# A change to a kernel

A Trainium2 kernel in raw Bass. Each change is traced through the code before it is run; then its result is given, and at the end why.

## The inputs

From the reference program:

~~~python
kernel_name = 'mk_sandwich_d1_jaxref_r8_410b5a'
~~~

The reference program's inputs, by name, type and shape:

~~~text
L0_attn_u: float32 [1, 2048, 128]
L0_attn_w_in: float32 [384, 128]
L0_attn_b_in: float32 [384]
L0_attn_conv_w: float32 [384, 3]
L0_attn_conv_b: float32 [384]
L0_attn_w1: float32 [64, 33]
L0_attn_b1: float32 [64]
L0_attn_w2: float32 [256, 64]
L0_attn_b2: float32 [256]
L0_attn_filt_bias: float32 [2, 128]
L0_attn_filt_decay: float32 [2, 128]
L0_attn_w_out: float32 [128, 128]
L0_attn_b_out: float32 [128]
L0_ffn_wq: float32 [128, 128]
L0_ffn_bq: float32 [128]
L0_ffn_wk: float32 [128, 128]
L0_ffn_bk: float32 [128]
L0_ffn_wv: float32 [128, 128]
L0_ffn_bv: float32 [128]
L0_ffn_wo: float32 [128, 128]
L0_ffn_bo: float32 [128]
L0_ffn_ln1_g: float32 [128]
L0_ffn_ln1_b: float32 [128]
L0_ffn_ln2_g: float32 [128]
L0_ffn_ln2_b: float32 [128]
L0_ffn_wr: float32 [128, 8]
L0_ffn_w1: float32 [8, 128, 512]
L0_ffn_b1: float32 [8, 512]
L0_ffn_w2: float32 [8, 512, 128]
L0_ffn_b2: float32 [8, 128]
~~~

## The kernel

This version passes the check below. Parts that the changes do not touch are left out, as marked.

~~~python
from contextlib import ExitStack
import numpy as np
import concourse.bass as bass
from concourse import mybir
ALU = mybir.AluOpType
ACT = mybir.ActivationFunctionType
# ... lines 7 to 12 stand in the diff
ORDER, EMB, HID = 2, 33, 64
FREQ = 10.0
LN_EPS = 1e-5
BANK = 512
NB = 8
# ... lines 18 to 25 left out
NH, HD = 16, 8
NE, FF = 8, 512
# ... lines 28 to 77 left out
def chain(eng, s):
    count = [0]
    def link(ins):
        count[0] += 1
        ins.then_inc(s, 1)
        eng.wait_ge(s, count[0])
    return link
class Norm:
    def __init__(self, nc, sb, sem, name):
        self.stats = sb(name + "_stats", [P, NT, 6], F32)
        self.mv = sb(name + "_mv", [P, NT, 2], F32)
        self.rstd = sb(name + "_rstd", [P, NT], F32)
# ... lines 90 to 98 stand in the diff
        dve.tensor_scalar(self.rstd[:, :], self.mv[:, :, 1], LN_EPS, None, ALU.add).then_inc(self.var_ready, 1)
    def scalar_sqrt(self, act):
        act.wait_ge(self.var_ready, 1)
        act.activation(self.rstd[:, :], self.rstd[:, :], ACT.Sqrt).then_inc(self.std_ready, 1)
    def vector_apply(self, dve, link, out, x):
# ... lines 104 to 111 left out
class Units:
    def __init__(self):
        self.who, self.base = [], {}
# ... lines 115 to 119 left out
    def taken(self, who, below):
        return sum(x in (who, "B") for x in self.who[:below])
def hyena(nc, a, x1, ident):
# ... lines 123 to 144 left out
    with ExitStack() as ctx:
        def sb(name, shape, dt=F32):
            return ctx.enter_context(nc.sbuf_tensor("hy_" + name, shape, dt))
        def sem(name):
            return ctx.enter_context(nc.semaphore("hy_" + name))
        ps = ctx.enter_context(nc.psum_tensor("hy_ps", [P, NB, BANK], F32))
# ... lines 151 to 172 left out
        w1 = sb("w1", [HID, EMB])
        w2 = sb("w2", [P, 2, HID])
        b1 = sb("b1", [HID, 1])
# ... lines 176 to 199 left out
        pe_unit = sem("pe_unit")
# ... lines 201 to 215 left out
        def taken(eng, below):
            if n := u.taken("A", below):
                eng.wait_ge(act_taken, n)
            if n := u.taken("D", below):
                eng.wait_ge(dve_taken, n)
# ... lines 221 to 224 left out
        block = ctx.enter_context(nc.Block())
# ... lines 226 to 242 left out
        def _(sp):
            for j, v in enumerate(tiles_of(a["u"])):
                sp.dma_start(x1[H1 * j:H1 * j + H1, :, :], v).then_inc(x_loaded, 16)
            sp.wait_ge(tables_loaded, 16 * len(tables))
            sp.dma_start(m_fwd[:, :, :].rearrange("p a b -> p (a b)"), a["c_fwd"]).then_inc(fwd_loaded, 16)
            sp.dma_start(m_inv[:, :, :].rearrange("p a b -> p (a b)"), a["c_inv"][0:P, :]).then_inc(inv_loaded, 16)
            sp.dma_start(m_inv_i[:, :, :].rearrange("p a b -> p (a b)"), a["c_inv"][R:R + P, :]).then_inc(inv_loaded, 16)
            for o in range(ORDER):
                taken(sp, u.number(f"h{o}_spec", 9))
                sp.dma_start(spec_re[R:P, :, :], spec_re[0:R, :, :]).then_inc(spec_copied, 16)
                sp.dma_start(spec_im[0:R, :, :], spec_im[R:P, :, :]).then_inc(spec_copied, 16)
# ... lines 254 to 273 left out
        def take_spec(o, who, take):
            half, spec = (slice(0, R), spec_re) if who == "A" else (slice(R, P), spec_im)
            for n in range(9):
                dst = spec[half, spec_blocks(n), :].rearrange("p a b -> p (a b)")
# ... lines 278 to 292 left out
        def _(pool):
# ... lines 294 to 296 left out
            pool.dma_start(w2_T[HID:HID + 1, :], a["b2"].rearrange("(o d) -> o d", o=1)).then_inc(row_loaded, 16)
# ... lines 298 to 308 left out
            for n in range(8):
                pool.wait_ge(dve_taken, u.taken("D", u.number("filt", n) + 1))
# ... lines 311 to 314 left out
        def _(act):
            for dst, src in small:
                act.dma_start(dst, src).then_inc(small_loaded, 16)
# ... lines 318 to 342 left out
        def _(dve):
# ... lines 344 to 422 left out
        def _(pe):
# ... lines 424 to 490 left out
            for i in range(NT):
                b = start_unit("proj", i)
                edges = {0: 0, NT - 1: 1}
                for k in range(3):
                    lhs = shifted(i, k)
# ... lines 496 to 503 left out
            for o in range(ORDER):
# ... lines 505 to 512 left out
                for n in range(8):
                    taken(pe, u.number(f"v{o}_spec", n + 2))
                    b = start_unit(f"v{o}_back", n)
                    for q in range(4):
                        k1 = 4 * n + q
                        parts = [(0, 0, R), (H1, R, R)] if k1 == 0 else [(k1, 0, P)]
                        for k, at, w in parts:
                            dst = b[:, P * q + at:P * q + at + w]
# ... lines 521 to 550 left out
def attention_operands(nc, a, x1, z, vs, ident, scr):
# ... lines 552 to 556 left out
    with ExitStack() as ctx:
        def sb(name, shape, dt=F32):
            return ctx.enter_context(nc.sbuf_tensor("op_" + name, shape, dt))
        def sem(name):
            return ctx.enter_context(nc.semaphore("op_" + name))
        ps = ctx.enter_context(nc.psum_tensor("op_ps", [P, NB, BANK], F32))
        zn = sb("zn", [P, NT, D])
        h_T = sb("h_T", [P, L])
        w = {n: sb("w" + n, [P, D]) for n in "qkv"}
        bias = {n: sb("bias_" + n, [P, 1]) for n in "qk"}
# ... lines 567 to 573 left out
        loaded = sem("loaded")
        chain_d = sem("chain")
        pe_unit = sem("pe_unit")
        taken = sem("taken")
        zn_ready = sem("zn_ready")
        ones_ready = sem("ones_ready")
        full_ready = sem("full_ready")
# ... lines 581 to 586 left out
        loads = [(w[n][:, :], a["w" + n]) for n in "qkv"]
# ... lines 588 to 591 left out
        block = ctx.enter_context(nc.Block())
        @block.sync
        def _(sp):
            for dst, src in loads:
                sp.dma_start(dst, src).then_inc(loaded, 16)
            for m, n in enumerate("qk"):
                for i, s in enumerate((part1_ready, part2_ready, part3_ready)):
                    sp.wait_ge(s, m + 1)
                    sp.dma_start(scr[n][:, i, :, :], parts[n][i][:, :]).then_inc(stored, 16)
            sp.wait_ge(stored, 96)
        @block.gpsimd
        def _(pool):
            pool.memset(vs[:, :, :, HD:HD + 1], 1.0).then_inc(ones_ready, 1)
        @block.scalar
        def _(act):
            norm_1.scalar_sqrt(act)
            norm_2.scalar_sqrt(act)
            for m, n in enumerate("qk"):
                act.wait_ge(full_ready, m + 1)
                act.activation(parts[n][0][:, :], full[n][:, :], ACT.Copy).then_inc(part1_ready, 1)
                act.wait_ge(rest1_ready, m + 1)
                act.activation(parts[n][1][:, :], full[n][:, :], ACT.Copy).then_inc(part2_ready, 1)
        @block.vector
        def _(dve):
# ... lines 616 to 623 left out
                dve.tensor_scalar(h_T[:, BANK * n:BANK * n + BANK], bank("h_T", n), g1[:, 0:1], be1[:, 0:1],
                                  ALU.mult, ALU.add).then_inc(taken, 1)
            for m, name in enumerate("qk"):
                scale = HD ** -0.5 if name == "q" else 1.0
# ... lines 628 to 649 left out
        def _(pe):
            pe.wait_ge(zn_ready, 1)
            for n in range(4):
                for i in range(4):
                    ins = pe.transpose(bank("h_T", n)[:, P * i:P * i + P], zn[:, 4 * n + i, :], ident[:, :])
                ins.then_inc(pe_unit, 1)
            pe.wait_ge(loaded, 16 * len(loads))
            for name in "qk":
                for n in range(4):
                    pe.wait_ge(taken, n + 1 if name == "q" else 4)
                    pe.matmul(bank(name, n), w[name][:, :], h_T[:, BANK * n:BANK * n + BANK], start=True, stop=True)\
                      .then_inc(pe_unit, 1)
            for n in range(4):
                pe.wait_ge(taken, u.number("v", n) - NB + 1)
                for i in range(4):
                    m = 4 * n + i
                    ins = pe.matmul(bank("v", n)[:, P * i:P * i + P], h_T[:, P * m:P * m + P], w["v"][:, :],
                                    start=True, stop=True)
                ins.then_inc(pe_unit, 1)
PARTS = 3
# ... lines 670 to 672 left out
G = 3
AHEAD = NT + 4
CHUNK = L // BANK
N_STEP = NH * NT
def attention(nc, vs, ident, scr):
    loops = (NH - 1) // G
    assert loops * G == NH - 1
    body = G * NT
    with ExitStack() as ctx:
        def sb(name, shape, dt=F32):
            return ctx.enter_context(nc.sbuf_tensor("at_" + name, shape, dt))
        def sem(name):
            return ctx.enter_context(nc.semaphore("at_" + name))
# ... lines 686 to 718 left out
        block = ctx.enter_context(nc.Block())
        @block.sync
        def _(sp):
            def load(h, b):
                q = scr["q"][bass.ds(h, 1)].rearrange("o a e t -> (o a e) t")
                sp.dma_start(q_op[b][0:ROWS, :],
                             q.rearrange("(o r) t -> o r t", o=1).to_broadcast([PARTS, PARTS * HD, L]))\
                  .then_inc(op_loaded[b], 16)
                for c in range(PARTS):
                    k = scr["k"][bass.ds(h, 1), c:c + 1].rearrange("o a e t -> (o a e) t")
                    sp.dma_start(k_op[b][PARTS * HD * c:PARTS * HD * (c + 1), :],
                                 k.rearrange("(o e) t -> o e t", o=1).to_broadcast([PARTS, HD, L]))\
                      .then_inc(op_loaded[b], 16)
            def neg_rows(h, b):
                sp.wait_ge(neg_T_ready, h + 1)
                sp.dma_start(q_op[b][MROW:MROW + PARTS, :], neg_T[:, :]).then_inc(row_loaded, 16)
            def store(h, b):
                sp.wait_ge(o_taken, h + 2)
# ... lines 737 to 739 left out
            def head(h, r, load_next):
                neg_rows(h + 1, (r + 1) % G)
                sp.wait_ge(score_ready, (h + 1) * (2 * NT))
                if load_next:
                    load(h + G, r)
                elif h == NH - G:
                    sp.nop().then_inc(op_loaded[NH % G], 16 * N_LOAD)
                store(h, r)
            sp.wait_ge(zeroed, 1)
# ... lines 749 to 757 left out
            for b in range(G):
                sp.wait_ge(o_stored[b], 16 * CHUNK * (1 + len(range(b, NH, G))))
        @block.gpsimd
        def _(pool):
            link = chain(pool, pool_chain)
            for b in range(G):
                link(pool.memset(q_op[b][:, :].bitcast(F32), 0.0))
                link(pool.memset(k_op[b][:, :].bitcast(F32), 0.0))
                link(pool.memset(k_op[b][MROW:MROW + PARTS, :], 1.0))
                link(pool.memset(v_op[b][:, :, :], 0.0))
            link(pool.memset(neg_parts[:, :], 0.0))
            link(pool.tensor_copy(ident_b[:, :], ident[:, :]))
            pool.nop().then_inc(zeroed, 1)
            for h in range(G):
                pool.tensor_copy(v_op[h][:, :, 0:HD + 1], vs[:, h, :, :]).then_inc(v_ready, 1)
            with pool.Fori(0, loops - 1) as it:
                for r in range(G):
                    pool.wait_ge(pv_done, it * body + (FREE_PROB + (r + 1) * NT))
                    pool.tensor_copy(v_op[r][:, :, 0:HD + 1], vs[:, bass.ds(it * G + (G + r), 1), :, :]
                                     .rearrange("p o i e -> p (o i) e")).then_inc(v_ready, 1)
            pool.wait_ge(pv_done, FREE_PROB + (NH - G) * NT)
            pool.tensor_copy(v_op[(NH - 1) % G][:, :, 0:HD + 1], vs[:, NH - 1, :, :]).then_inc(v_ready, 1)
        @block.scalar
        def _(act):
# ... lines 782 to 788 left out
            def take_neg(h, first=False):
# ... lines 790 to 792 left out
                act.activation(neg_T[:, :], ps_t[0:PARTS * NT, 0:P], ACT.Copy).then_inc(neg_T_ready, 1)
            def take_out(h, it, r):
                act.wait_ge(pv_done, h * NT + (FREE_PROB + NT))
                act.wait_ge(o_stored[r], it * (16 * CHUNK) + 16 * CHUNK)
                act.activation(o_out[r][:, :], ps_o[:, :], ACT.Copy).then_inc(o_taken, 1)
            act.nop().then_inc(exp_done, FREE_SCORE)
            act.nop().then_inc(o_taken, 1)
            for b in range(G):
                act.nop().then_inc(o_stored[b], 16 * CHUNK)
# ... lines 802 to 814 left out
        def _(dve):
            def maxima(t, n):
                for c in range(CHUNK):
                    dve.wait_ge(max_mm, t * CHUNK + (c + 1))
                    dve.tensor_reduce(maxes[:, n % NT, c:c + 1], ps_m[:, (n * CHUNK + c) % 3, :], AX.X, ALU.max)\
                       .then_inc(max_done, 1)
            def negate(h, first=False):
                dve.wait_ge(max_done, h * (NT * CHUNK) + (FREE_MAX + NT * CHUNK))
# ... lines 823 to 826 left out
                part = [neg_parts[:, NT * i:NT * (i + 1)] for i in range(PARTS)]
                dve.tensor_copy(part[0], neg[:, :]).then_inc(neg_chain, 1)
                dve.wait_ge(neg_chain, h * 4 + 2)
                dve.tensor_tensor(neg[:, :], neg[:, :], part[0], ALU.subtract).then_inc(neg_chain, 1)
                dve.wait_ge(neg_chain, h * 4 + 3)
                dve.tensor_copy(part[1], neg[:, :]).then_inc(neg_chain, 1)
# ... lines 833 to 835 left out
            dve.nop().then_inc(max_done, FREE_MAX)
# ... lines 837 to 848 left out
        def _(pe):
            def scores(s, n, halves=range(2)):
                b, k = n // NT % G, n % NT
                for half in halves:
                    pe.wait_ge(exp_done, s * 2 + (half + 1))
                    for c in range(2):
                        at = BANK * (2 * half + c)
# ... lines 856 to 858 left out
            def max_scores(t, n, it, banks=range(CHUNK)):
                b, i = n // NT % G, n % NT
                if i == 0 and banks[0] == 0:
                    pe.wait_ge(op_loaded[b], (it + n // NT // G + 1) * (16 * N_LOAD))
                for c in banks:
                    pe.wait_ge(max_done, t * CHUNK + (c + 1))
                    pe.matmul(ps_m[:, (n * CHUNK + c) % 3, :], q_op[b][0:MROW, P * i:P * (i + 1)],
                              k_op[b][0:MROW, BANK * c:BANK * (c + 1)], start=True, stop=True).then_inc(max_mm, 1)
# ... lines 867 to 870 left out
            def outputs(s, n, h):
                b, k = n // NT % G, n % NT
                if k == 0:
                    pe.wait_ge(v_ready, h + 1)
                    pe.wait_ge(o_taken, h + 1)
                pe.wait_ge(exp_done, s * 2 + (FREE_SCORE + 2))
                for j in range(CHUNK):
                    ins = pe.matmul(ps_o[32 * j:32 * j + 32, :], v_op[b][:, k, :],
                                    prob[n % 3][:, BANK * j:BANK * (j + 1)], start=(k == 0), stop=(k == NT - 1))
                ins.then_inc(pv_done, 1)
            pe.nop().then_inc(pv_done, FREE_PROB)
# ... lines 882 to 887 left out
            with pe.Fori(0, loops) as it:
                for q in range(body):
                    n = q + 1
                    if n % NT == 0:
                        pe.wait_ge(row_loaded, it * (16 * G) + (n // NT + 1) * 16)
# ... lines 893 to 898 left out
                    max_scores(it * body + m, m, it, [1])
                    if turned:
                        pe.wait_ge(neg_T_ready, it * G + (q // NT + 2))
                    scores(it * body + n, n, [1])
                    max_scores(it * body + m, m, it, [2, 3])
                    outputs(it * body + q, q, it * G + q // NT)
            for s in range(loops * body + 1, N_STEP):
# ... lines 906 to 912 stand in the diff
        def sem(name):
            return ctx.enter_context(nc.semaphore("ao_" + name))
        ps = ctx.enter_context(nc.psum_tensor("ao_ps", [P, NB, BANK], F32))
        o_T = sb("o_T", [P, L])
        sums = sb("sums", [P, L])
        wo = sb("wo", [P, D])
        bo = sb("bo", [P, D])
        g2 = sb("g2", [P, 1])
        be2 = sb("be2", [P, 1])
        zn = sb("zn2", [P, NT, D])
        norm_3 = Norm(nc, sb, sem, "norm_3")
        loaded = sem("loaded")
        heads_loaded = sem("heads_loaded")
        chain_d = sem("chain")
# ... lines 927 to 933 stand in the diff
        block = ctx.enter_context(nc.Block())
        @block.sync
        def _(sp):
            sp.dma_start(sums[:, :], scr["o"][:, HD:HD + 1, :].to_broadcast([NH, HD, L])).then_inc(heads_loaded, 16)
# ... lines 938 to 946 stand in the diff
            dve.wait_ge(loaded, 16 * len(loads))
            dve.tensor_tensor(z[:, :, :], z[:, :, :],
                              bo[:, :].rearrange("p (o d) -> p o d", o=1).to_broadcast([P, NT, D]), ALU.add)
            dve.wait_ge(heads_loaded, 32)
            for n in range(4):
                c = slice(BANK * n, BANK * n + BANK)
                link(dve.reciprocal(sums[:, c], sums[:, c]))
                dve.tensor_tensor(o_T[:, c], o_T[:, c], sums[:, c], ALU.mult).then_inc(o_ready, 1)
            for n in range(4):
                dve.wait_ge(pe_unit, n + 1)
                ins = dve.tensor_tensor(z[:, 4 * n:4 * n + 4, :], ps[:, n, :].rearrange("p (i d) -> p i d", d=D),
                                        z[:, 4 * n:4 * n + 4, :], ALU.add)
            link(ins)
            norm_3.vector_stats(dve, link, z)
            norm_3.vector_apply(dve, link, zn, z).then_inc(zn_ready, 1)
# ... lines 962 to 968 stand in the diff
                pe.wait_ge(o_ready, n + 1)
                if n == 0:
                    pe.wait_ge(loaded, 16 * len(loads))
                for i in range(4):
                    m = 4 * n + i
                    ins = pe.matmul(ps[:, n, P * i:P * i + P], o_T[:, P * m:P * m + P], wo[:, :], start=True, stop=True)
                ins.then_inc(pe_unit, 1)
            pe.wait_ge(zn_ready, 1)
            for n in range(4):
                for i in range(4):
# ... lines 979 to 988 stand in the diff
        def sem(name):
            return ctx.enter_context(nc.semaphore("ex_" + name))
# ... lines 991 to 999 stand in the diff
        b2 = sb("b2_rows", [NE, D])
        wr = sb("wr", [P, NE])
        order = sb("order", [P, 3, P])
        ones = sb("ones_p", [P, P])
        rank = sb("rank", [P, NE])
        logits = sb("logits", [P, NT, NE])
        masked = sb("masked", [P, NT, NE])
        probs = sb("probs", [P, NT, NE])
        cand = sb("cand", [P, NT, NE])
        peak = sb("peak", [P, NT])
        chosen = sb("chosen", [P, NT, 2, NE])
        upto = [sb(f"upto{b}", [P, NT, 2 * NE]) for b in range(2)]
        before = sb("before_tile", [P, NT, 2 * NE])
        kept = sb("kept", [P, NT, 2, NE])
        part = sb("part", [P, NT, 2, NE])
# ... lines 1015 to 1028 stand in the diff
        b1_e_ready = sem("b1_e_ready")
        logits_mm = sem("logits_mm")
        shifted_ready = sem("shifted_ready")
        exp_ready = sem("router_exp_ready")
# ... lines 1033 to 1071 stand in the diff
            link(pool.memset(ones[:, :], 1.0))
# ... lines 1073 to 1082 stand in the diff
            def bias_of(e, b):
                act.activation(b1_e[b][:, :], b1_T[:, bass.ds(e * FT, FT)], ACT.Copy).then_inc(b1_e_ready, 1)
                act.wait_ge(b1_e_ready, e + 1)
            def hidden(s, n, e):
                b = n // CHUNK % 2
                if n % CHUNK == 0:
                    bias_of(e, b)
                for f in range(FT):
# ... lines 1091 to 1104 stand in the diff
        def _(dve):
            link = chain(dve, chain_d)
            wide = lambda v: v.rearrange("p (i o) -> p i o", o=1).to_broadcast([P, NT, NE])
            rank_b = rank[:, :].rearrange("p (o e) -> p o e", o=1).to_broadcast([P, NT, NE])
            def choose(values, w):
                link(dve.tensor_reduce(peak[:, :], values[:, :, :], AX.X, ALU.max))
                link(dve.tensor_tensor(cand[:, :, :], values[:, :, :], wide(peak[:, :]), ALU.is_ge))
# ... lines 1112 to 1117 left out
            dve.tensor_tensor(cand[:, :, :], logits[:, :, :], wide(peak[:, :]), ALU.subtract).then_inc(shifted_ready, 1)
            dve.wait_ge(exp_ready, 1)
# ... lines 1120 to 1134 left out
            dve.tensor_tensor(before[:, :, :], now, chosen[:, :, :, :].rearrange("p i w e -> p i (w e)"),
                              ALU.subtract).then_inc(counts_ready, 1)
# ... lines 1137 to 1140 left out
            for w in range(2):
                ins = dve.tensor_tensor(part[:, :, w, :], kept[:, :, w, :], probs[:, :, :], ALU.mult)
            link(ins)
            link(dve.tensor_reduce(share[:, :, :].rearrange("p i w -> p (i w)"),
                                   part[:, :, :, :].rearrange("p i w e -> p (i w) e"), AX.X, ALU.add))
            link(dve.tensor_tensor(total[:, :], share[:, :, 0], share[:, :, 1], ALU.add))
            link(dve.tensor_scalar(total[:, :], total[:, :], float(np.finfo(np.float32).eps), None, ALU.max))
# ... lines 1148 to 1212 stand in the diff
            last = upto[(NT.bit_length() - 2) % 2][:, NT - 1:NT, :]
            cnt = ps_r[:, 0, 0:NT * w]
            pe.matmul(cnt, order[:, 0, :], last.to_broadcast([P, NT, w]), start=True, stop=False)
            pe.matmul(cnt, order[:, 1, :], before[:, :, :], start=False, stop=False)
            pe.matmul(cnt.rearrange("p (i w) -> p i w", w=w)[:, :, NE:w], ones[:, :],
# ... lines 1218 to 1250 stand in the diff
            vs = att.enter_context(nc.sbuf_tensor("vs", [P, NH, NT, HD + 1], F32))
# ... lines 1252 to 1259 stand in the diff
    from concourse import mybir as _mybir
    from concourse.bass_utils import run_bass_kernel_spmd as _run
    nc = _bacc.Bacc("TRN2", target_bir_lowering=False, num_devices=1)
    arrays, a = {}, {"attn": {}, "ffn": {}, "const": {}}
    named = [(k, _np.ascontiguousarray(v)) for k, v in inputs.items()] + list(shape_constants().items())
# ... lines 1265 to 1274 left out
~~~

## The check

Each version is built for the chip and then run in the instruction-level simulator with its race detector on. The run must end, and the outputs must be finite and agree with the reference within bounds. A version can fail by a data race, a semaphore race, a deadlock, NaN or inf, wrong values, a read of memory that it has not written, or a refusal by the build. The simulator fills memory that was never written with NaN and refuses most reads of bytes that still belong to an earlier tile.

## Change 1, to the kernel above

~~~diff
--- before.py
+++ after.py
@@ -7,6 +7,7 @@
 AX = mybir.AxisListType
 F32 = mybir.dt.float32
 BF16 = mybir.dt.bfloat16
+F32R = mybir.dt.float32r
 P = 128
 L, D = 2048, 128
 NT = L // P
@@ -90,9 +91,13 @@
         self.var_ready = sem(name + "_var_ready")
         self.std_ready = sem(name + "_std_ready")
     def vector_stats(self, dve, link, x):
-        for i in range(NT):
+        link(self.vector_stats_of(dve, x, range(NT)))
+        self.vector_var(dve, link)
+    def vector_stats_of(self, dve, x, tiles):
+        for i in tiles:
             ins = dve.bn_stats(self.stats[:, i, :], x[:, i, :])
-        link(ins)
+        return ins
+    def vector_var(self, dve, link):
         for i in range(NT):
             ins = dve.bn_aggr(self.mv[:, i, :], self.stats[:, i, :])
         link(ins)
@@ -906,7 +911,7 @@
                 scores(s, s)
                 outputs(s - 1, s - 1, NH - 1)
             outputs(N_STEP - 1, N_STEP - 1, NH - 1)
-def attention_output(nc, a, z, h_T, ident, scr):
+def attention_output(nc, a, z, h_T, h_part, ew, ident, scr):
     with ExitStack() as ctx:
         def sb(name, shape, dt=F32):
             return ctx.enter_context(nc.sbuf_tensor("ao_" + name, shape, dt))
@@ -927,7 +932,10 @@
         o_ready = sem("o_ready")
         pe_unit = sem("pe_unit")
         zn_ready = sem("zn2_ready")
-        taken = sem("taken")
+        hi_ready = sem("hi_ready")
+        full_ready = sem("full_ready")
+        w_loaded = [sem(f"w_loaded{b}") for b in range(2)]
+        w_hi_ready = sem("w_hi_ready")
         col = lambda v: v.rearrange("(p o) -> p o", o=1)
         loads = [(wo[:, :], a["wo"]), (bo[:, :], bcast_rows(a["bo"], P)), (g2[:, :], col(a["ln2_g"])),
                  (be2[:, :], col(a["ln2_b"]))]
@@ -938,9 +946,23 @@
             sp.dma_start(o_T[:, :], scr["o"][:, 0:HD, :]).then_inc(heads_loaded, 16)
             for dst, src in loads:
                 sp.dma_start(dst, src).then_inc(loaded, 16)
+            for e in range(2):
+                ew.load(sp, a, e, e, w_loaded[e])
+        @block.gpsimd
+        def _(pool):
+            for e in range(2):
+                pool.wait_ge(w_hi_ready, e + 1)
+                ew.pool_lo(pool, e)
         @block.scalar
         def _(act):
+            for e in range(2):
+                act.wait_ge(w_loaded[e], 32)
+                ew.scalar_hi(act, e).then_inc(w_hi_ready, 1)
             norm_3.scalar_sqrt(act)
+            for n in range(4):
+                act.wait_ge(pe_unit, 4 + n + 1)
+                act.activation(h_part["hi"][:, BANK * n:BANK * n + BANK], ps[:, 4 + n, :], ACT.Identity,
+                               bias=be2[:, 0:1], scale=g2[:, 0:1]).then_inc(hi_ready, 1)
         @block.vector
         def _(dve):
             link = chain(dve, chain_d)
@@ -962,7 +984,12 @@
             for n in range(4):
                 dve.wait_ge(pe_unit, 4 + n + 1)
                 dve.tensor_scalar(h_T[:, BANK * n:BANK * n + BANK], ps[:, 4 + n, :], g2[:, 0:1], be2[:, 0:1],
-                                  ALU.mult, ALU.add).then_inc(taken, 1)
+                                  ALU.mult, ALU.add).then_inc(full_ready, 1)
+            for n in range(4):
+                c = slice(BANK * n, BANK * n + BANK)
+                dve.wait_ge(full_ready, n + 1)
+                dve.wait_ge(hi_ready, n + 1)
+                dve.tensor_tensor(h_part["lo"][:, c], h_T[:, c], h_part["hi"][:, c].bitcast(F32), ALU.subtract)
         @block.tensor
         def _(pe):
             for n in range(4):
@@ -979,10 +1006,32 @@
                     ins = pe.transpose(ps[:, 4 + n, P * i:P * i + P], zn[:, 4 * n + i, :], ident[:, :])
                 ins.then_inc(pe_unit, 1)
 FT = FF // P
-def experts(nc, a, x1, z, h_T, ident, out):
+W_PARTS = ("hi", "lo")
+class ExpertWeights:
+    def __init__(self, nc, ctx):
+        def sb(name, shape, dt=F32):
+            return ctx.enter_context(nc.sbuf_tensor("ew_" + name, shape, dt))
+        self.w1 = [sb(f"w1_{b}", [P, FF]) for b in range(2)]
+        self.w2 = [sb(f"w2_{b}", [P, FT, D]) for b in range(2)]
+        self.w1_part = [{p: sb(f"w1_{p}{b}", [P, FF], F32R) for p in W_PARTS} for b in range(2)]
+        self.w2_part = [{p: sb(f"w2_{p}{b}", [P, FT, D], F32R) for p in W_PARTS} for b in range(2)]
+    def load(self, sp, a, e, b, loaded):
+        w1 = a["w1"][bass.ds(e, 1)].rearrange("o p f -> (o p) f")
+        w2 = a["w2"].rearrange("e (f p) d -> e p f d", p=P)[bass.ds(e, 1)].rearrange("o p f d -> (o p) f d")
+        sp.dma_start(self.w1[b][:, :], w1).then_inc(loaded, 16)
+        sp.dma_start(self.w2[b][:, :, :], w2).then_inc(loaded, 16)
+    def scalar_hi(self, act, b):
+        act.activation(self.w1_part[b]["hi"][:, :], self.w1[b][:, :], ACT.Copy)
+        return act.activation(self.w2_part[b]["hi"][:, :, :], self.w2[b][:, :, :], ACT.Copy)
+    def pool_lo(self, pool, b):
+        pool.tensor_tensor(self.w1_part[b]["lo"][:, :], self.w1[b][:, :], self.w1_part[b]["hi"][:, :].bitcast(F32),
+                           ALU.subtract)
+        return pool.tensor_tensor(self.w2_part[b]["lo"][:, :, :], self.w2[b][:, :, :],
+                                  self.w2_part[b]["hi"][:, :, :].bitcast(F32), ALU.subtract)
+def experts(nc, a, x1, z, h_T, h_part, ew, ident, scr, out):
     steps = NE * CHUNK
     body = 2 * CHUNK
-    loops = NE // 2 - 1
+    loops = (NE - 2) // 2
     with ExitStack() as ctx:
         def sb(name, shape, dt=F32):
             return ctx.enter_context(nc.sbuf_tensor("ex_" + name, shape, dt))
@@ -991,9 +1040,13 @@
         ps_h = ctx.enter_context(nc.psum_tensor("ps_h", [P, FT, BANK], F32))
         ps_y = ctx.enter_context(nc.psum_tensor("ps_y", [P, 2, BANK], F32))
         ps_r = ctx.enter_context(nc.psum_tensor("ps_r", [P, 2, BANK], F32))
-        w1 = [sb(f"ew1_{b}", [P, FF]) for b in range(2)]
-        w2 = [sb(f"ew2_{b}", [P, FT, D]) for b in range(2)]
         hid = [[sb(f"hid{b}_{f}", [P, BANK]) for f in range(FT)] for b in range(2)]
+        hid_hi = [[sb(f"hid_hi{b}_{f}", [P, BANK], F32R) for f in range(FT)] for b in range(2)]
+        hid_lo = [[sb(f"hid_lo{b}_{f}", [P, BANK], F32R) for f in range(FT)] for b in range(2)]
+        y_0 = sb("y_0", [P, L])
+        y_gated = [sb(f"y_gated{b}", [P, BANK]) for b in range(2)]
+        y_T = sb("y_T", [P, L])
+        gate_b = [sb(f"gate_b{b}", [P, L]) for b in range(2)]
         b1_rows = sb("b1_rows", [NE * FT, P])
         b1_T = sb("b1_T", [P, NE * FT])
         b1_e = [sb(f"b1_e{b}", [P, FT]) for b in range(2)]
@@ -1015,14 +1068,14 @@
         share = sb("share", [P, NT, 2])
         total = sb("total", [P, NT])
         gate = sb("gate", [P, NE, NT])
-        gate_e = [sb(f"gate_e{b}", [P, NT]) for b in range(2)]
         gate_T = sb("gate_T", [NE, L])
         norm_4 = Norm(nc, sb, sem, "norm_4")
         loaded = sem("loaded")
         w_loaded = [sem(f"w_loaded{b}") for b in range(2)]
+        w_hi_ready = sem("w_hi_ready")
+        w_split = sem("w_split")
         consts = sem("consts")
         pool_chain = sem("pool_chain")
-        rank_chain = sem("rank_chain")
         chain_d = sem("chain")
         b1_turned = sem("b1_turned")
         b1_ready = sem("b1_ready")
@@ -1033,39 +1086,56 @@
         counts_ready = sem("counts_ready")
         count_mm = sem("count_mm")
         gate_ready = sem("gate_ready")
-        gate_e_ready = sem("gate_e_ready")
         gate_turned = sem("gate_turned")
         gate_T_ready = sem("gate_T_ready")
+        gate_stored = sem("gate_stored")
+        gate_loaded = [sem(f"gate_loaded{b}") for b in range(2)]
         bias_mm = sem("bias_mm")
+        bias_added = sem("bias_added")
         hid_mm = sem("hid_mm")
-        hid_ready = sem("hid_ready")
+        hi_ready = sem("hi_ready")
+        lo_ready = sem("lo_ready")
         y_mm = sem("y_mm")
         y_taken = sem("y_taken")
+        y_added = sem("y_added")
+        y_turned = sem("y_turned")
         out_ready = sem("out_ready")
         out_stored = sem("out_stored")
         block = ctx.enter_context(nc.Block())
-        w1_v = a["w1"]
-        w2_v = a["w2"].rearrange("e (f p) d -> e p f d", p=P)
         @block.sync
         def _(sp):
-            def load(e, b):
-                sp.dma_start(w1[b][:, :], w1_v[bass.ds(e, 1)].rearrange("o p f -> (o p) f")).then_inc(w_loaded[b], 16)
-                sp.dma_start(w2[b][:, :, :], w2_v[bass.ds(e, 1)].rearrange("o p f d -> (o p) f d"))\
-                  .then_inc(w_loaded[b], 16)
-            loads = [(b1_rows[:, :], a["b1"].rearrange("e (f p) -> (e f) p", p=P)), (wr[:, :], a["wr"]),
+            loads = [(wr[:, :], a["wr"]), (b1_rows[:, :], a["b1"].rearrange("e (f p) -> (e f) p", p=P)),
                      (order[:, :, :].rearrange("p k q -> p (k q)"), a["c_before"]), (b2[:, :], a["b2"])]
             for dst, src in loads:
                 sp.dma_start(dst, src).then_inc(loaded, 16)
-            load(0, 0)
-            load(1, 1)
-            with sp.Fori(0, loops) as it:
+            for e in (2, 3):
+                ew.load(sp, a, e, e % 2, w_loaded[e % 2])
+            def load_gates(e, b):
+                sp.dma_start(gate_b[b][:, :], scr["gate"][bass.ds(e, 1), :].to_broadcast([P, L]))\
+                  .then_inc(gate_loaded[b], 16)
+            sp.wait_ge(gate_T_ready, CHUNK)
+            sp.dma_start(scr["gate"][:, :], gate_T[:, :]).then_inc(gate_stored, 16)
+            sp.wait_ge(gate_stored, 16)
+            load_gates(0, 0)
+            load_gates(1, 1)
+            def after(it, b):
+                sp.wait_ge(y_taken, it * body + (b + 1) * CHUNK)
+                sp.wait_ge(y_added, it * body + (b + 1) * CHUNK)
+                load_gates(it * 2 + (2 + b), b)
+            with sp.Fori(0, loops - 1) as it:
                 for b in range(2):
-                    sp.wait_ge(y_mm, it * body + CHUNK * (b + 1))
-                    load(it * 2 + (b + 2), b)
+                    after(it, b)
+                    sp.wait_ge(w_split, it * 2 + (b + 1))
+                    ew.load(sp, a, it * 2 + (4 + b), b, w_loaded[b])
+            for b in range(2):
+                after(loops - 1, b)
             sp.wait_ge(out_ready, 1)
             for j, v in enumerate(tiles_of(out)):
                 sp.dma_start(v, x1[H1 * j:H1 * j + H1, :, :]).then_inc(out_stored, 16)
             sp.wait_ge(out_stored, 16 * NJ)
+        def split(eng, n, f):
+            return eng.tensor_tensor(hid_lo[n % 2][f][:, :], hid[n % 2][f][:, :],
+                                     hid_hi[n % 2][f][:, :].bitcast(F32), ALU.subtract)
         @block.gpsimd
         def _(pool):
             link = chain(pool, pool_chain)
@@ -1073,10 +1143,16 @@
             for e in range(NE):
                 link(pool.memset(rank[:, e:e + 1], float(NE - e)))
             pool.nop().then_inc(consts, 1)
+            for s in range(CHUNK):
+                for f in range(FT):
+                    pool.wait_ge(hi_ready, s * FT + f + 1)
+                    split(pool, s, f).then_inc(lo_ready, 1)
+            with pool.Fori(0, loops) as it:
+                for b in range(2):
+                    pool.wait_ge(w_hi_ready, it * 2 + (b + 1))
+                    ew.pool_lo(pool, b).then_inc(w_split, 1)
         @block.scalar
         def _(act):
-            act.wait_ge(shifted_ready, 1)
-            act.activation(probs[:, :, :], cand[:, :, :], ACT.Exp).then_inc(exp_ready, 1)
             act.wait_ge(b1_turned, 1)
             act.activation(b1_T[:, :], ps_r[:, 1, 0:NE * FT], ACT.Copy).then_inc(b1_ready, 1)
             act.wait_ge(b1_ready, 1)
@@ -1091,14 +1167,27 @@
                     act.wait_ge(hid_mm, s * FT + (f + 1))
                     if f == 0 and not (isinstance(s, int) and s < 2):
                         act.wait_ge(y_mm, s - 1)
-                    act.activation(hid[n % 2][f][:, :], ps_h[:, f, :], ACT.Relu, bias=b1_e[b][:, f:f + 1])\
-                       .then_inc(hid_ready, 1)
+                    act.activation(hid[n % 2][f][:, :], ps_h[:, f, :], ACT.Relu, bias=b1_e[b][:, f:f + 1])
+                    act.activation(hid_hi[n % 2][f][:, :], ps_h[:, f, :], ACT.Relu, bias=b1_e[b][:, f:f + 1])\
+                       .then_inc(hi_ready, 1)
+            def keep_y_0(s):
+                act.wait_ge(y_mm, s + 1)
+                act.activation(y_0[:, BANK * s:BANK * s + BANK], ps_y[:, s % 2, :], ACT.Copy).then_inc(y_taken, 1)
             hidden(0, 0, 0)
-            hidden(1, 1, 0)
+            act.wait_ge(shifted_ready, 1)
+            act.activation(probs[:, :, :], cand[:, :, :], ACT.Exp).then_inc(exp_ready, 1)
+            for s in range(1, CHUNK + 1):
+                hidden(s, s, s // CHUNK)
+                keep_y_0(s - 1)
             with act.Fori(0, loops) as it:
-                for q in range(2, body + 2):
-                    hidden(it * body + q, q, it * 2 + q // CHUNK)
-            for s in range(loops * body + 2, steps):
+                for q in range(body):
+                    n = q + CHUNK + 1
+                    if n % CHUNK == 1:
+                        act.wait_ge(y_mm, it * body + (n - 1))
+                        act.wait_ge(w_loaded[(n // CHUNK + 1) % 2], it * 32 + 32)
+                        ew.scalar_hi(act, (n // CHUNK + 1) % 2).then_inc(w_hi_ready, 1)
+                    hidden(it * body + n, n, it * 2 + n // CHUNK)
+            for s in range(loops * body + CHUNK + 1, steps):
                 hidden(s, s, s // CHUNK)
             norm_4.scalar_sqrt(act)
         @block.vector
@@ -1148,65 +1237,127 @@
             link(dve.reciprocal(total[:, :], total[:, :]))
             link(dve.tensor_scalar(total[:, :], total[:, :], KEEP, None, ALU.mult))
             link(dve.tensor_tensor(part[:, :, 0, :], part[:, :, 0, :], part[:, :, 1, :], ALU.add))
-            link(dve.tensor_tensor(gate[:, :, :].rearrange("p e i -> p i e"), part[:, :, 0, :], wide(total[:, :]),
-                                   ALU.mult))
-            dve.nop().then_inc(gate_ready, 1)
-            dve.nop().then_inc(y_taken, 2)
-            def outputs(s, n, e):
-                b = n // CHUNK % 2
-                if n % CHUNK == 0:
-                    dve.tensor_copy(gate_e[b][:, :], gate[:, bass.ds(e, 1), :].rearrange("p o i -> p (o i)"))\
-                       .then_inc(gate_e_ready, 1)
-                    dve.wait_ge(gate_e_ready, e + 1)
-                dve.wait_ge(y_mm, s + 1)
-                dve.wait_ge(y_taken, s + 2)
-                for i in range(4):
-                    m = 4 * (n % CHUNK) + i
-                    ins = dve.scalar_tensor_tensor(out=z[:, m, :], in0=ps_y[:, n % 2, P * i:P * i + P],
-                                                   scalar=gate_e[b][:, m:m + 1], in1=z[:, m, :],
-                                                   op0=ALU.mult, op1=ALU.add)
-                ins.then_inc(y_taken, 1)
-            with dve.Fori(0, loops + 1) as it:
-                for q in range(body):
-                    outputs(it * body + q, q, it * 2 + q // CHUNK)
-            for n in range(4):
+            dve.tensor_tensor(gate[:, :, :].rearrange("p e i -> p i e"), part[:, :, 0, :], wide(total[:, :]),
+                              ALU.mult).then_inc(gate_ready, 1)
+            for n in range(CHUNK):
                 dve.wait_ge(gate_turned, n + 1)
                 dve.tensor_copy(gate_T[:, BANK * n:BANK * n + BANK], ps_r[0:NE, n % 2, :]).then_inc(gate_T_ready, 1)
-            dve.wait_ge(y_taken, steps + 2)
-            for n in range(4):
+            def lows(s, n, tiles):
+                for f in tiles:
+                    dve.wait_ge(hi_ready, s * FT + (f + 1))
+                    if f == 0:
+                        dve.wait_ge(y_mm, s - 1)
+                    split(dve, n, f).then_inc(lo_ready, 1)
+            def add_bias(n):
                 dve.wait_ge(bias_mm, n + 1)
-                ins = dve.tensor_tensor(z[:, 4 * n:4 * n + 4, :], ps_h[:, n, :].rearrange("p (i d) -> p i d", d=D),
-                                        z[:, 4 * n:4 * n + 4, :], ALU.add)
-            link(ins)
-            norm_4.vector_stats(dve, link, z)
+                return dve.tensor_tensor(z[:, 4 * n:4 * n + 4, :], ps_r[:, n % 2, :].rearrange("p (i d) -> p i d", d=D),
+                                         z[:, 4 * n:4 * n + 4, :], ALU.add).then_inc(bias_added, 1)
+            def gated(s, n):
+                b, c = n // CHUNK % 2, n % CHUNK
+                if c == 0:
+                    k = n // CHUNK
+                    dve.wait_ge(gate_loaded[b], (s - c) * 2 + (16 if b == 0 else 8))
+                dve.wait_ge(y_mm, s + 1)
+                dve.tensor_tensor(y_gated[n % 2][:, :], ps_y[:, n % 2, :], gate_b[b][:, BANK * c:BANK * c + BANK],
+                                  ALU.mult).then_inc(y_taken, 1)
+            def summed(s, n):
+                c = slice(BANK * (n % CHUNK), BANK * (n % CHUNK) + BANK)
+                dve.wait_ge(y_taken, s + 1)
+                dve.wait_ge(y_added, s - (CHUNK - 1))
+                return dve.tensor_tensor(y_T[:, c], y_T[:, c], y_gated[n % 2][:, :], ALU.add).then_inc(y_added, 1)
+            for n in range(2):
+                add_bias(n)
+            lows(CHUNK, CHUNK, range(FT))
+            dve.wait_ge(gate_loaded[0], 16)
+            for c in range(CHUNK):
+                dve.wait_ge(y_taken, c + 1)
+                at = slice(BANK * c, BANK * c + BANK)
+                dve.tensor_tensor(y_T[:, at], y_0[:, at], gate_b[0][:, at], ALU.mult).then_inc(y_added, 1)
+            with dve.Fori(0, loops) as it:
+                for q in range(body):
+                    n = q + CHUNK
+                    s = it * body + n
+                    gated(s, n)
+                    lows(s + 1, n + 1, [0])
+                    summed(s, n)
+                    lows(s + 1, n + 1, range(1, FT))
+            for n in range(2, CHUNK):
+                add_bias(n)
+            last = steps - 1
+            for s in range(steps - CHUNK, last):
+                gated(s, s)
+                lows(s + 1, s + 1, [0])
+                summed(s, s)
+                lows(s + 1, s + 1, range(1, FT))
+            def from_turned(n):
+                dve.wait_ge(y_turned, n + 1)
+                dve.wait_ge(bias_added, CHUNK)
+                return dve.tensor_tensor(z[:, 4 * n:4 * n + 4, :], ps_h[:, n, :].rearrange("p (i d) -> p i d", d=D),
+                                         z[:, 4 * n:4 * n + 4, :], ALU.add)
+            from_turned(0)
+            link(from_turned(1))
+            norm_4.vector_stats_of(dve, z, range(0, NT // 2))
+            gated(last, last)
+            summed(last, last)
+            from_turned(2)
+            link(from_turned(3))
+            link(norm_4.vector_stats_of(dve, z, range(NT // 2, NT)))
+            norm_4.vector_var(dve, link)
             link(norm_4.vector_apply(dve, link, z, z))
             dve.tensor_tensor(x1[:, :, :], x1[:, :, :], z[:, :, :], ALU.add).then_inc(out_ready, 1)
         @block.tensor
         def _(pe):
-            def hidden(s, n, it):
+            def products(dst, terms):
+                for i, (lhs, rhs) in enumerate(terms):
+                    ins = pe.matmul(dst, lhs, rhs, start=(i == 0), stop=(i == len(terms) - 1))
+                return ins
+            def hidden(s, n):
                 b, c = n // CHUNK % 2, n % CHUNK
-                if c == 0:
-                    pe.wait_ge(w_loaded[b], (it + n // body + 1) * 32)
                 for f in range(FT):
                     if not (isinstance(s, int) and s == 0):
-                        pe.wait_ge(hid_ready, (s - 1) * FT + (f + 1))
-                    pe.matmul(ps_h[:, f, :], w1[b][:, P * f:P * f + P], h_T[:, BANK * c:BANK * c + BANK],
-                              start=True, stop=True).then_inc(hid_mm, 1)
+                        pe.wait_ge(hi_ready, (s - 1) * FT + (f + 1))
+                    w = {p: ew.w1_part[b][p][:, P * f:P * f + P] for p in W_PARTS}
+                    h = {p: h_part[p][:, BANK * c:BANK * c + BANK] for p in W_PARTS}
+                    products(ps_h[:, f, :], [(w["hi"], h["hi"]), (w["hi"], h["lo"]), (w["lo"], h["hi"])])\
+                        .then_inc(hid_mm, 1)
             def second(s, n):
                 b = n // CHUNK % 2
-                pe.wait_ge(hid_ready, s * FT + FT)
-                pe.wait_ge(y_taken, s + 1)
+                dst = ps_y[:, n % 2, :]
+                w = ew.w2_part[b]
+                pe.wait_ge(hi_ready, s * FT + FT)
+                if not (isinstance(s, int) and s < 2):
+                    pe.wait_ge(y_taken, s - 1)
+                for f in range(FT):
+                    for p in W_PARTS:
+                        pe.matmul(dst, w[p][:, f, :], hid_hi[n % 2][f][:, :], start=(f == 0 and p == "hi"), stop=False)
+                for f in range(FT):
+                    pe.wait_ge(lo_ready, s * FT + (f + 1))
+                    ins = pe.matmul(dst, w["hi"][:, f, :], hid_lo[n % 2][f][:, :], start=False, stop=(f == FT - 1))
+                ins.then_inc(y_mm, 1)
+            def turn_gates(n):
+                if n >= 2:
+                    pe.wait_ge(gate_T_ready, n - 1)
                 for i in range(4):
-                    for f in range(FT):
-                        ins = pe.matmul(ps_y[:, n % 2, P * i:P * i + P], hid[n % 2][f][:, P * i:P * i + P],
-                                        w2[b][:, f, :], start=(f == 0), stop=(f == FT - 1))
-                ins.then_inc(y_mm, 1)
+                    ins = pe.transpose(ps_r[0:NE, n % 2, P * i:P * i + P], gate[:, :, 4 * n + i], ident[:, :])
+                ins.then_inc(gate_turned, 1)
+            def biases(n):
+                if n >= 2:
+                    pe.wait_ge(bias_added, n - 1)
+                pe.wait_ge(gate_T_ready, CHUNK)
+                for i in range(4):
+                    m = 4 * n + i
+                    ins = pe.matmul(ps_r[:, n % 2, P * i:P * i + P], gate_T[:, P * m:P * m + P], b2[:, :],
+                                    start=True, stop=True)
+                ins.then_inc(bias_mm, 1)
             pe.wait_ge(loaded, 64)
             for i in range(NT):
                 ins = pe.matmul(ps_r[:, 0, NE * i:NE * i + NE], h_T[:, P * i:P * i + P], wr[:, :], start=True, stop=True)
             ins.then_inc(logits_mm, 1)
             pe.transpose(ps_r[:, 1, 0:NE * FT], b1_rows[:, :], ident[0:NE * FT, 0:NE * FT]).then_inc(b1_turned, 1)
-            hidden(0, 0, 0)
+            hidden(0, 0)
+            for s in range(2):
+                hidden(s + 1, s + 1)
+                second(s, s)
             pe.wait_ge(counts_ready, 1)
             pe.wait_ge(consts, 1)
             w = 2 * NE
@@ -1218,33 +1369,47 @@
                       last[:, :, 0:NE].to_broadcast([P, NT, NE]), start=False, stop=False, skip_group_check=True)
             pe.matmul(cnt, order[:, 2, :], chosen[:, :, :, :].rearrange("p i w e -> p (i w e)"), start=False,
                       stop=True).then_inc(count_mm, 1)
+            hidden(3, 3)
+            second(2, 2)
+            pe.wait_ge(gate_ready, 1)
+            for n in range(CHUNK):
+                turn_gates(n)
+            hidden(4, 4)
+            second(3, 3)
+            for n in range(2):
+                biases(n)
             with pe.Fori(0, loops) as it:
                 for q in range(body):
-                    hidden(it * body + (q + 1), q + 1, it)
-                    second(it * body + q, q)
-            for s in range(loops * body, steps):
-                if s + 1 < steps:
-                    hidden(s + 1, s + 1, 0)
+                    n = q + CHUNK
+                    s = it * body + n
+                    if (n + 1) % CHUNK == 0:
+                        pe.wait_ge(w_split, it * 2 + (n + 1) // CHUNK - 1)
+                    hidden(s + 1, n + 1)
+                    second(s, n)
+            for n in range(2, CHUNK):
+                biases(n)
+            for s in range(steps - CHUNK, steps - 1):
+                hidden(s + 1, s + 1)
                 second(s, s)
-            pe.wait_ge(gate_ready, 1)
-            for n in range(4):
-                if n >= 2:
-                    pe.wait_ge(gate_T_ready, n - 1)
-                for i in range(4):
-                    ins = pe.transpose(ps_r[0:NE, n % 2, P * i:P * i + P], gate[:, :, 4 * n + i], ident[:, :])
-                ins.then_inc(gate_turned, 1)
-            for n in range(4):
-                pe.wait_ge(gate_T_ready, n + 1)
+            def turn_y(n):
+                pe.wait_ge(y_added, steps - CHUNK + n + 1)
+                pe.wait_ge(hi_ready, steps * FT)
                 for i in range(4):
                     m = 4 * n + i
-                    ins = pe.matmul(ps_h[:, n, P * i:P * i + P], gate_T[:, P * m:P * m + P], b2[:, :], start=True, stop=True)
-                ins.then_inc(bias_mm, 1)
+                    ins = pe.transpose(ps_h[:, n, P * i:P * i + P], y_T[:, P * m:P * m + P], ident[:, :])
+                ins.then_inc(y_turned, 1)
+            for n in range(2):
+                turn_y(n)
+            second(steps - 1, steps - 1)
+            for n in range(2, CHUNK):
+                turn_y(n)
 def hyena_moe_layer(nc, a, out):
     with ExitStack() as ctx:
         x1 = ctx.enter_context(nc.sbuf_tensor("x1", [P, NT, D], F32))
         ident = ctx.enter_context(nc.sbuf_tensor("ident", [P, P], F32))
         scr = {n: nc.dram_tensor("scr_" + n, (NH, PARTS, HD, L), BF16).ap() for n in "qk"}
         scr["o"] = nc.dram_tensor("scr_o", (NH, HD + 1, L), F32).ap()
+        scr["gate"] = nc.dram_tensor("scr_gate", (NE, L), F32).ap()
         hyena(nc, a["attn"] | a["const"], x1, ident)
         z = ctx.enter_context(nc.sbuf_tensor("z", [P, NT, D], F32))
         with ExitStack() as att:
@@ -1252,8 +1417,10 @@
             attention_operands(nc, a["ffn"], x1, z, vs, ident, scr)
             attention(nc, vs, ident, scr)
         h_T = ctx.enter_context(nc.sbuf_tensor("h_T2", [P, L], F32))
-        attention_output(nc, a["ffn"], z, h_T, ident, scr)
-        experts(nc, a["ffn"] | a["const"], x1, z, h_T, ident, out)
+        h_part = {p: ctx.enter_context(nc.sbuf_tensor("h_T2_" + p, [P, L], F32R)) for p in W_PARTS}
+        ew = ExpertWeights(nc, ctx)
+        attention_output(nc, a["ffn"], z, h_T, h_part, ew, ident, scr)
+        experts(nc, a["ffn"] | a["const"], x1, z, h_T, h_part, ew, ident, scr, out)
 def kernel(**inputs):
     import numpy as _np
     import concourse.bacc as _bacc
~~~

### Trace

1. Inventory, in diff order.
- F32R is added. `Norm.vector_stats` splits into `vector_stats_of` and `vector_var`.
- `attention_output`: `taken` becomes `full_ready`; `hi_ready`, `w_loaded`, `w_hi_ready` are new. Experts 0 and 1 are loaded and split; ACT writes `h_part["hi"]` from banks 4..7, DVE writes `h_part["lo"]`.
- `ExpertWeights`: raw buffers and F32R parts. `loops` is still 3.
- `experts` buffers: `hid_hi`, `hid_lo`, `y_0`, `y_gated`, `y_T`, `gate_b`, and many semaphores.
- SP: weight loads from expert 2; gate store and broadcast loads.
- Pool: splits for steps 0..3, then weight lows. ACT: `keep_y_0`, weight highs in the loop.
- DVE: lows, gating, sums, split final norm. PE: three-term products, transposed outputs, moved gate and bias work, `turn_y`.
- Top level: `scr["gate"]`, `h_part`, `ew`.

2. Norm. `vector_stats` still links after the last `bn_stats` and the last `bn_aggr`. The late norm calls tiles 0..7 without a link and tiles 8..15 with one. ScalarE and VectorE queues are strict FIFO by the Trainium skill's PSUM page, so the linked increment of tiles 8..15, which VectorE waits for, also covers the first half before `vector_var`. Same coverage as the single link.

3. Weights in `attention_output`. Each expert has two DMAs, and ACT waits for 32. Pool waits `w_hi_ready` e+1, incremented by the second activation. Highs and lows are then read in a new Block. `pool_lo` writes F32R and reads highs bitcast to F32, all in SBUF, legal for Pool.

4. `h_part`. ACT waits `pe_unit` 4+n+1, then reads `ps[:, 4 + n, :]`; `be2` and `g2` were covered by PE's wait on `loaded` before unit 1. DVE waits for the same value and reads the same bank in `tensor_scalar`. Can these two reads overlap? Yes, at n=0 both may start together. The bytes are only read, PE finished the bank before the wait, and nothing writes it again in this block, so no value depends on the order. The Trainium skill's page "PSUM — Partial Sum Buffer" says that hardware raises a collision for two reads on one bank and quadrant. The lines do not order them. This is a real silicon exposure; whether the simulator's detector counts a read against a read is not shown. It stays open as a risk. The low part waits `full_ready` and `hi_ready` n+1, and so is ordered.

5. Space. Persistent: `x1` 8, `ident` 0.5, `z` 8, `h_T` 8, `h_part` 16, `ew` 24 KiB. Experts: hid family 48, `y_0`, `y_T`, `y_gated`, `gate_b` 36, `gate_T` 8, the rest about 15. That is near 164 KiB, far from 208. PSUM is 4+2+2 = 8 banks.

6. Weight rotation. ACT at n=5, it=0 waits `y_mm` 4: `second(3)` is done, so expert 0's parts are free; buffer (5//4+1)%2 = 0 takes expert 2 with `w_loaded[0]` 32. At n=9 it waits `y_mm` 8 and fills buffer 1 with expert 3. At it=2, n=9 it needs `w_loaded[1]` 96, from experts 3, 5, 7. SP loads 2, 3, then 4, 5, 6, 7, each after `w_split` it*2+b+1. PE at n=7 waits `w_split` it*2+1 before `hidden(8)`, and at n=11 waits it*2+2; the last value, 6, equals Pool's total. `second(7)` needs no ACT step 9, so ACT's `y_mm` 8 wait cannot close a cycle.

7. `lo_ready` has two producers: Pool for 1..16, DVE from 17. Can DVE's first increment stand in for a Pool one? DVE runs `add_bias(0)` and `add_bias(1)` first, waiting for `bias_mm` 2. PE issues `biases` after `second(3, 3)`, whose last wait is `lo_ready` 16. So DVE starts only after all sixteen, and the mix is ordered.

8. `y_taken` also has two producers: ACT for 1..4, DVE from 5. DVE waits `y_taken` c+1 up to 4 in the `y_0` loop before `gated(4)`. SP's first wait, 4, can be met only by ACT. `second(s)` waits s-1, which frees bank s%2: for s=4 it is 3, the take of s=2.

9. Hidden buffers. ACT step s waits `y_mm` s-1, so `second(s-2)` is finished, and it had waited for every low of s-2. Thus `hid`, `hid_hi` and `hid_lo` of parity s%2 are free; Pool's s=2 split is covered through `hi_ready`. PE rewrites `ps_h[:, f, :]` after `hi_ready`, incremented by the second of ACT's two reads.

10. Gates. `gate_T` is complete at 4, stored, waited at 16, then broadcast. DVE's wait: s=4, b=1 gives 16; s=8, b=0 gives 32; s=12, b=1 gives 32; s=28, b=1 gives 64. The load counts are 1, 2, 2, 4, matching. SP reloads `gate_b[0]` after `y_added` 4 and `gate_b[1]` after `y_taken` 8; iterations 0 and 1 load 2..5, and the last `after` pair loads 6 and 7.

11. Router start. PE runs `hidden(1)`, `second(0)`, `hidden(2)`, `second(1)` before `counts_ready`. ACT does step 0, waits `shifted_ready` (needs logits, issued before `hidden(0)`), then goes on. `second(2)` needs `y_taken` 1, from ACT after step 1. No cycle. `ps_r` bank 1 was read into `b1_T` before any `hi_ready`, so `turn_gates(1)` is ordered. `biases(0)` waits `gate_T_ready` 4; `biases(2)` waits `bias_added` 1.

12. Values. `second` gives `w2.T @ hid`, [D, tokens]; start is true only for the first product into the bank, so `has_written` accumulates properly. Terms hi·hi, lo·hi and hi·lo remain, and only lo·lo is dropped. `y_T` block 0 starts from `y_0 * gate_b[0]`; `summed(4)` waits `y_added` 1. `gate_T` columns are tokens P*m+j, as are those of `h_T` and `y_T`.

13. Tail. PE's loop ends with `hidden(28)`, `second(27)`; DVE's ends with lows(28), so `add_bias(2)` and `biases(2)` meet. `turn_y(0)` waits `y_added` 29 and `hi_ready` 128; `turn_y(1)` waits 30. DVE reads both, then `gated(31)` waits `y_mm` 32 from the `second(31)` issued after `turn_y(1)`. `turn_y(3)` waits 32, from `summed(31)`. `from_turned` waits `bias_added` 4. All counts are reachable.

14. Weighing. No count, rotation or accumulation fails. The riskiest new access is the weight high rewritten in the loop, closed by `act.wait_ge(y_mm, it * body + (n - 1))`. The one item left is the pair of unordered reads of banks 4..7, which changes no data in itself but would be a bank conflict if the detector follows the silicon rule for reads. The forecast is a pass, with that as the main doubt.

Verdict before the run: it passes the check (chance of passing: 68 in 100).

### Result

The version failed with a data race.

~~~text
PsumBankConflict: PSUM bank conflict (core 0): Activation READ(ao_ps) and the earlier DVE READ(ao_ps) both use PSUM bank 4, partitions 0-31, and nothing orders them: the earlier instruction is DVE instruction #1568 and engine Activation is only synchronized with DVE instructions through #1567.
Prior Instruction I-6860 : DVE TensorScalarPtr wait:S[ao_pe_unit]>=5 out=[dt.float32@h_T2_set:[[2048, 128], [1, 512]]] in=[dt.float32@ao_ps_set+2048:[[4096, 128], [1, 512]], dt.float32@ao_g2_set:[[1, 128], [1, 1]], dt.float32@ao_be2_set:[[1, 128], [1, 1]]] op0=AluOpType.mult reverse0=False op1=AluOpType.add reverse1=False apply_transpose=False is_tensor_scalar_addr=False is_scalar_tensor_tensor=False is_tensor_tensor_scan=False negate_second_output=False  update:S[ao_full_ready]++1
Current Instruction I-6772 : ACT Activation wait:S[ao_pe_unit]>=5 out=[dt.float32r@h_T2_hi_set:[[2048, 128], [1, 512]]] in=[dt.float32@ao_ps_set+2048:[[4096, 128], [1, 512]], dt.float32@ao_be2_set:[[1, 128], [1, 1]], dt.float32@ao_g2_set:[[1, 128], [1, 1]], 0] func=ActivationFunctionType.Identity  update:S[ao_hi_ready]++1
~~~

## Trying a fix

Step 4 found this fault and left it open. Both instructions wait for `ao_pe_unit` at 5, the n=0 value, and read bank 4: DVE #1568 (I-6860) and Activation I-6772. ACT must wait for DVE's `full_ready` n+1, incremented after DVE's read of the same bank.

~~~diff
--- before.py
+++ after.py
@@ -961,5 +961,5 @@
             norm_3.scalar_sqrt(act)
             for n in range(4):
-                act.wait_ge(pe_unit, 4 + n + 1)
+                act.wait_ge(full_ready, n + 1)
                 act.activation(h_part["hi"][:, BANK * n:BANK * n + BANK], ps[:, 4 + n, :], ACT.Identity,
                                bias=be2[:, 0:1], scale=g2[:, 0:1]).then_inc(hi_ready, 1)
~~~

Each `full_ready` increment follows DVE's read of bank 4+n, which itself waited for PE, so the new wait orders ACT behind both. DVE needs `hi_ready` only after all four increments, so no cycle arises. Counts reach 4 and no space is added. In `experts` the shared banks look separated by `y_taken`, `hi_ready` and `bias_added`. The main risk is a second fault in that long block, which this early stop may have hidden. Chance of passing: 82 in 100.

The patched version passed the check.

The pass confirms that ScalarE's read of each bank 4+n now follows VectorE's; the patched version was not run on a chip. The one changed line cures the fault, since the two reads can no longer coincide. It also fixes the order, so ScalarE can no longer read a bank before VectorE has read it, but VectorE may still read the next bank while ScalarE reads this one. The feared second fault did not show, and the printed lines show no other place to mend.

## Why change 1 failed

The rule that decides the case is in the Trainium skill's "PSUM — Partial Sum Buffer": two different engines may not access one bank in one 32-partition quadrant at the same time, reads against reads included. A shared wait on the producer orders each reader behind PE, but neither reader behind the other.

Before the change, VectorE alone read banks 4 to 7 here.

A chip would meet this fault if the reads overlap: the skill page reports `PSUM_COLLISION`, status 1004, and colliding reads that mostly return wrong data.

The trace in hindsight. Step 4 went wrong in its weighing. It found the pair, saw that nothing orders it, and then wrote "The bytes are only read, PE finished the bank before the wait, and nothing writes it again in this block, so no value depends on the order." The skill page that it cites says the opposite: colliding readers mostly get wrong data. Step 14 repeated the error as "changes no data in itself". Step 4 also left open whether the check counts a read against a read; the run shows that it does. The absence of any wait on `full_ready` in ScalarE's loop was visible before the run.

Step 4 also says that PE waited on `loaded` before unit 1, which holds, so `be2` and `g2` were never the trouble. Step 10's load counts hold: the wait of 32 at s=12 on buffer 1 matches its second load, and 64 at s=28 its fourth. Step 5 added wrongly: its own figures, 64.5 persistent, 48, 36, 8 and about 15, come to about 172 KiB, not 164, which is still below 208.

To carry over. When a change adds an engine's access to a PSUM bank, a read included, check that a chain of waits orders it against every other engine's access to the same bank and quadrant, whichever columns each touches; a wait on the producer that two readers share does not order the readers.
